# A change to a kernel

A Trainium2 kernel in raw Bass. Each change is traced through the code before it is run; then its result is given, and at the end why.

## The inputs

The reference program's inputs, by name, type and shape:

~~~text
x: float32 [64, 64, 128]
ctx_1024: float32 [64, 64, 128]
g_xattn: float32 [2]
g_ffn: float32 [2]
L0_xattn_Wq: float32 [128, 128]
L0_xattn_Wk: float32 [128, 128]
L0_xattn_Wv: float32 [128, 128]
L0_xattn_Wo: float32 [128, 128]
L0_ffn_ln1_w: float32 [2, 128]
L0_ffn_ln1_b: float32 [2, 128]
L0_ffn_ln2_w: float32 [2, 128]
L0_ffn_ln2_b: float32 [2, 128]
L0_ffn_wq: float32 [2, 128, 128]
L0_ffn_wk: float32 [2, 128, 128]
L0_ffn_wv: float32 [2, 128, 128]
L0_ffn_wo: float32 [2, 128, 128]
L0_ffn_bq: float32 [2, 128]
L0_ffn_bk: float32 [2, 128]
L0_ffn_bv: float32 [2, 128]
L0_ffn_bo: float32 [2, 128]
L0_ffn_gate_w: float32 [2, 128, 8]
L0_ffn_gate_b: float32 [2, 8]
L0_ffn_e_w1: float32 [2, 8, 128, 512]
L0_ffn_e_b1: float32 [2, 8, 512]
L0_ffn_e_w2: float32 [2, 8, 512, 128]
L0_ffn_e_b2: float32 [2, 8, 128]
L1_xattn_Wi_w: float32 [8, 384]
L1_xattn_Wi_b: float32 [8]
L1_xattn_Wf_w: float32 [8, 384]
L1_xattn_Wf_b: float32 [8]
L1_xattn_gn_w: float32 [128]
L1_xattn_gn_b: float32 [128]
L1_ffn_weight_int8: int8 [128, 128]
L1_ffn_weight_scale: float32 [128, 1]
L1_ffn_bias: float32 [128]
~~~

## The kernel

This version passes the check below. Parts that the changes do not touch are left out, as marked.

~~~python
from contextlib import ExitStack
import concourse.bass as bass
from concourse import mybir
P = 128
NSEQ, SEQ, D = 64, 64, 128
TOK = NSEQ * SEQ
NT = TOK // P
SPT = P // SEQ
HEADS, HD = 16, 8
MH, MHD = 8, 16
NE, DFF = 8, 512
CH = DFF // P
BLK = 512
NB = TOK // BLK
SUB = BLK // P
LAYERS = 2
# ... lines 17 to 41 left out
GROUP = 2
NGROUP = NT // GROUP
LAND = 3
LEAD = GROUP + LAND
AHEAD = GROUP + 5
RING = 8
ACT_GROUPS = 4
HALF = NT // 2
# ... lines 50 to 95 left out
def straight(steps, hooks=(), n=NT):
    hooks = dict(hooks)
    for i in range(n + max(step[0] for step in steps)):
        if i in hooks:
            hooks[i]()
        for step in steps:
            t = i - step[0]
            if 0 <= t < n:
                step[1](t, t % 2, *(t % buffers for buffers in step[2:]))
# ... lines 105 to 141 left out
def build(nc, A, out):
    with ExitStack() as ctx:
# ... lines 144 to 151 left out
        x_res = sb("x_res", [P, NT * D])
        inner_all = sb("inner_all", [P, TOK + QN])
        h_all = sb("h_all", [P, TOK + QN])
        inner, h_t = inner_all[:, 0:TOK], h_all[:, 0:TOK]
# ... lines 156 to 158 left out
        wx = sb("wx", [P, 4, D])
        V_END = VBUFS * SPT * HEADS * (HD + 1)
        W_END = V_END + LAYERS * 4 * D
# ... lines 162 to 166 left out
        wself = shared[:, V_END:W_END].rearrange("p (l k d) -> p l k d", l=LAYERS, k=4)
# ... lines 168 to 182 left out
        tg = sb("tg", [P, 4])
# ... lines 184 to 187 left out
        ones_row = sb("ones_row", [1, P])
# ... lines 189 to 200 left out
        before = sb("before", [NSEQ, NSEQ])
# ... lines 202 to 225 left out
        obias = sb("obias", [P, LAYERS, D])
# ... lines 227 to 254 left out
        yts = sb("yts", [P, 2, P])
# ... lines 256 to 304 left out
        csum = sb("csum", [P, NT, MH])
# ... lines 306 to 327 left out
        ps_o = psum("ps_o", 512)
        ps_xa = psum("ps_xa", 1024)
        ps_x, ps_a = ps_xa[:, 0:512], ps_xa[:, 512:1024]
        ps_v = psum("ps_v", 512)
# ... lines 332 to 348 left out
        S = {n: sem(n) for n in names.split()}
# ... lines 350 to 361 left out
        CROSS, SELF0, PRE0, SELF1, PRE1, MLSTM = (k * NT for k in range(6))
# ... lines 363 to 372 left out
        CHUNK = NT // NCHUNK
# ... lines 374 to 428 left out
        def _(sp):
# ... lines 430 to 481 left out
            sp.wait_ge(S["xn_ready"], PRE0 + NT)
# ... lines 483 to 495 left out
            def fill_rhs(g):
                sp.dma_start(rhs_all[0:ROWS_IN, g * HALF:(g + 1) * HALF, :],
                             rhs_const[0:ROWS_IN, :, :].rearrange("p h n -> p (h n)").unsqueeze(1)
                             .to_broadcast([ROWS_IN, HALF, MH * SEQ])).then_inc(filled[g], 16)
            def fill_lhs(g):
                sp.dma_start(lhs_all[0:ROWS_IN, g * HALF * P:(g + 1) * HALF * P].rearrange("p (t c) -> p t c", c=P),
                             lhs_const[0:ROWS_IN, :].unsqueeze(1).to_broadcast([ROWS_IN, HALF, P])).then_inc(filled[g], 16)
# ... lines 503 to 522 left out
        def _(pool):
# ... lines 524 to 537 left out
            def head_mask(buf, hh, hd, width, rows_):
                for part_no in range(P // rows_):
                    part = buf[part_no * rows_:(part_no + 1) * rows_, :, :]
# ... lines 541 to 549 left out
            def routing_constants():
# ... lines 551 to 553 left out
                for half in range(2):
                    part = causal[half * 64:(half + 1) * 64, :, :]
                    select(part, [[0, 8], [-1, SEQ]], 0, 1, ALU.is_ge, NEG)
                fresh(pool.memset(causal_o[:, :, :], 0.0))
                for r in range(ROWGROUPS):
                    part = causal_o[r * 32:(r + 1) * 32, :, :]
                    select(part, [[0, KM_HEADS], [-1, SEQ]], 32 * ((r + 1) % 2), 1, ALU.is_ge, NEG)
# ... lines 561 to 577 left out
            def other_constants():
# ... lines 579 to 587 left out
                for s_ in range(SPT):
                    part = lhs_const[:, s_ * SEQ:(s_ + 1) * SEQ]
                    select(part, [[-1, SEQ]], 0, 1, ALU.not_equal, 1.0)
                    for j in range(TERMS):
                        select(part, [[0, SEQ]], -(ROW_M + SPT * j + s_), 1, ALU.not_equal, -1.0)
# ... lines 593 to 604 left out
                fresh(pool.iota(dump_col[:, :], pattern=[[0, NQUAD], [SEQ, QUAD]], base=TOK, channel_multiplier=0,
                                allow_small_or_imprecise_dtypes=True))
                fresh(pool.iota(col_off[:, :], pattern=[[0, NQUAD], [-SEQ, QUAD]], base=-TOK, channel_multiplier=SEQ,
                                allow_small_or_imprecise_dtypes=True))
                fresh(pool.memset(inner_all[:, TOK:TOK + QN], 0.0))
                fresh(pool.memset(h_all[:, TOK:TOK + QN], 0.0))
                CONSTS.append(n[0])
            def kbd_step(base):
                def fn(t, par):
                    pool.wait_ge(S["qk_ready"], base + t + 1)
                    for g in range(SPT):
                        i = pool.tensor_tensor(km[:, par, g, :, :],
                                               kts[:, par, g:g + 1, :].to_broadcast([P, KM_HEADS, SEQ]),
# ... lines 618 to 620 left out
            def inner_step(t, par):
                at = tile(inner, t)
                pool.tensor_tensor(at, tile(x_res, t), rstd[:, bass.ds(t, 1)].to_broadcast([P, D]), ALU.mult
# ... lines 624 to 626 left out
                pool.tensor_tensor(at, at, nbias[:, bass.ds(t, 1)].to_broadcast([P, D]), ALU.add
                                   ).then_inc(S["inner_ready"], 1)
                pool.wait_ge(S["inner_ready"], t + 1)
                pool.sem_inc(S["scores_begun"], 1)
                pool.tensor_tensor(at, at, obias[:, 0, :], ALU.add).then_inc(S["bias_added"], 1)
            def normalise(t, par):
                pool.wait_ge(S["rstd_ready"], CH_SELF1 + t // GROUP + 1)
# ... lines 634 to 645 stand in the diff
            def gather(t):
                seen(pool, S["turn_tr"], t + 1 - XBUFS)
                pool.indirect_dma_start(xg[:, t % XBUFS, :], None, x_d,
                                        bass.IndirectOffsetOnAxis(row_from[:, t:t + 1], 0)
                                        ).then_inc(xg_loaded[t % XBUFS], 16)
            def fetch(t, par):
# ... lines 652 to 661 left out
            pool.tensor_copy(slot_of[:, :, :], slot[:, :, :]).then_inc(S["slots_cast"], 1)
            pool.wait_ge(S["rows_known"], 1)
            pool.wait_ge(S["xa_stored"], 16)
            for t in range(NTURN):
                gather(t)
# ... lines 667 to 673 stand in the diff
                pool.tensor_copy(w2s[:, par, :].unsqueeze(1), w2[:, bass.ds(e, 1), :, :].rearrange("p e c d -> p e (c d)")
                                 ).then_inc(S["w2s_ready"], 1)
            pool.wait_ge(S["ffn_w_loaded"], 16 * 4)
            pool.wait_ge(S["tables_ready"], 1)
            def quad_rows(t, par):
                seen(pool, S["quad_hid"], t - 1)
                for g in range(QUAD):
                    q = pool.value_load(col_of[0:1, bass.ds(QUAD * t + g, 1)], min_val=0, max_val=TOK + QN - SEQ)
                    i = pool.tensor_copy(hs[:, par, g * SEQ:(g + 1) * SEQ], h_all[:, bass.ds(q, SEQ)])
                i.then_inc(S["hs_ready"], 1)
            pool.wait_ge(S["pre_sb"], 2 * NB)
            pipeline(pool, [(0, quad_rows), (1, second_weights)], NQUAD, 2)
            def operands(t, par, slot):
# ... lines 687 to 689 left out
                pool.tensor_tensor(km16[:, par, :, 2:4, :],
                                   h_t[:, bass.ds(t * P, P)].rearrange("p (s k) -> p s k", s=SPT).unsqueeze(2)
                                   .to_broadcast([P, SPT, 2, SEQ]),
                                   kmask4[:, 2:4, :].unsqueeze(1).to_broadcast([P, SPT, 2, SEQ]), ALU.mult)
# ... lines 694 to 703 left out
            x3 = x_res[:, :].rearrange("p (t d) -> p t d", d=D)
            pool.wait_ge(S["x_updated"], UPD["m"] + NCH)
            for q in range(NCH):
                pool.wait_ge(S["nbias_ready"], 3 + NCHUNK)
                pool.wait_ge(S["xn_ready"], NORM1 + (q + 1) * CHT)
                pool.tensor_tensor(x3[:, q * CHT:(q + 1) * CHT, :], x3[:, q * CHT:(q + 1) * CHT, :],
                                   rowb[:, R_B1:R_B1 + D].unsqueeze(1).to_broadcast([P, CHT, D]), ALU.add
                                   ).then_inc(S["biased"], 1)
            pool.wait_ge(S["biased"], NCH)
            def finish(t, par):
                pool.wait_ge(S["o1_ready"], t + 1)
                pool.tensor_tensor(x_res[:, bass.ds(t * QW, QW)], o1[:, par, :], x_res[:, bass.ds(t * QW, QW)], ALU.add
# ... lines 716 to 718 left out
        def _(act):
# ... lines 720 to 726 left out
            copied(wx[:, :, :].rearrange("p a d -> p (a d)"), ps_s[:, 0:4 * D])
            copied(rowb[:, 512:532], ps_v[:, 0:20])
            act.wait_ge(S["setup_copied"], 2)
            nc.scalar.activation(tg[:, :], rowb[:, R_G:R_G + 4], ACT.Tanh).then_inc(S["setup_copied"], 1)
            nc.scalar.preload_act_table_set("natural_log_exp_and_others")
            def take_over(t):
                seat = ps_a[:, 2 * P:4 * P]
                moves = {8: [(vec_t[:, :], seat[:, 0:78]), (wg_t[:, :, :], seat[:, 80:112].rearrange("p (a d) -> p a d", a=2)),
                             (w8t[:, :], seat[:, P:2 * P])],
                         9: [(rowb[:, 0:256], seat)], 10: [(rowb[:, 256:512], seat)],
                         11: [(obias[:, :, :].rearrange("p l d -> p (l d)"), seat)]}
                for dst, src in moves.get(t, ()):
                    nc.scalar.copy(dst, src).then_inc(S["setup_copied"], 1)
            def evac_t(base, l, vk, both):
                def fn(t, par):
                    act.wait_ge(S["xt_ready"], TB[base] + t + 1)
                    seen(act, S["v_proj"], ATT[base] + t)
                    if vk is None:
                        i = nc.scalar.copy(xcts[:, par, :, :].rearrange("p a k -> p (a k)"), ps_x[:, 0:2 * P])
                    else:
                        i = nc.scalar.activation(xts[:, par, :], ps_x[:, 0:P], ACT.Identity,
                                                 bias=vec(vk + 1, l), scale=vec(vk, l))
# ... lines 749 to 777 left out
            def exp_step(base):
                def fn(t, par):
                    act.wait_ge(S["shifted_ready"], ATT[base] + t + 1)
                    for half in range(2):
                        part = slice(512 * half, 512 * half + 512)
# ... lines 783 to 785 left out
            def evac_pt(base, half):
                def fn(t, par):
                    act.wait_ge(S["pt_ready"], 2 * ATT[base] + 2 * t + 1 + half)
                    nc.scalar.copy(probs_t[:, par, 512 * half:512 * half + 512], ps_v[:, :]).then_inc(S["pts_ready"], 1)
                return fn
            def evac_yt(base):
                def fn(t, par):
                    act.wait_ge(S["yt_ready"], ATT[base] + t + 1)
                    nc.scalar.copy(yts[:, par, :], ps_o[:, 2 * P:3 * P]).then_inc(S["yts_ready"], 1)
# ... lines 795 to 799 left out
            def pre_affine(g):
                act.wait_ge(S["pre_tr"], g + 1)
                seen(act, S["logits_ps"], g - 1)
                nc.scalar.activation(hx[:, g % 2, :], (ps_x, ps_a)[g % 2][:, :], ACT.Identity, bias=vec(3, 0),
                                     scale=vec(2, 0)).then_inc(S["pre_sb"], 1)
            def seq_affine(g):
                act.wait_ge(S["pre_tr"], NB + g + 1)
                nc.scalar.activation(h_t[:, g * BLK:(g + 1) * BLK], (ps_x, ps_a)[g % 2][:, :], ACT.Identity,
                                     bias=vec(3, 1), scale=vec(2, 1)).then_inc(S["pre_sb"], 1)
            def turn_affine(t, par):
                act.wait_ge(S["turn_tr"], t + 1)
                nc.scalar.activation(txs[:, par, :], (ps_x, ps_a)[par][:, 0:TURN], ACT.Identity, bias=vec(3, 0),
                                     scale=vec(2, 0)).then_inc(S["turn_x"], 1)
# ... lines 813 to 830 left out
            def route_exp(l, nr, nt):
# ... lines 832 to 835 left out
                nc.scalar.activation(e21[0:nr, 0:nt], e21[0:nr, 0:nt], ACT.Exp).then_inc(S["route_exp"], 1)
# ... lines 837 to 844 left out
            def act_onehots(n):
# ... lines 846 to 851 left out
                for a, j in enumerate(cols):
                    t = q + STRIDE * j
                    nc.scalar.activation(apart[:, n % 2, a, :], turn_col[:, :], ACT.Abs, bias=slot_half[:, c, t:t + 1],
                                         scale=-1.0).then_inc(S["apart_ready"], 1)
                act.wait_ge(S["apart_ready"], ACT_COLS * (n + 1))
                for a, j in enumerate(cols):
                    t = q + STRIDE * j
                    i = nc.scalar.activation(onehot_a[:, n % 2, j, :], apart[:, n % 2, a, :], ACT.Relu,
                                             bias=row_no[:, t:t + 1], scale=minus_row[:, t:t + 1])
# ... lines 861 to 870 left out
            straight([(0, group_root)] + attention(1, 1))
            def context_copy(g):
                act.wait_ge(S["cg_tr"], g + 1)
                nc.scalar.copy(ctx_t[:, g * BLK:(g + 1) * BLK], (ps_v, ps_o)[g % 2][:, :]).then_inc(S["cg_sb"], 1)
# ... lines 875 to 901 left out
            def m_norm(g):
                for t in range(g * SUB, (g + 1) * SUB):
                    nc.scalar.activation(tile(work, t), tile(x_res, t), ACT.Identity, bias=nbias[:, t:t + 1],
                                         scale=rstd[:, t:t + 1]).then_inc(S["xn_ready"], 1)
# ... lines 906 to 912 left out
            def softplus(g):
                part = gtmp[:, g * HALF:(g + 1) * HALF, :]
                act.wait_ge(S["gate_link"], g + 1)
                nc.scalar.activation(part, part, ACT.Exp).then_inc(S["gexp_ready"], 1)
                act.wait_ge(S["gexp_ready"], g + 1)
                nc.scalar.activation(part, part, ACT.Ln, bias=1.0).then_inc(S["gln_ready"], 1)
# ... lines 919 to 928 left out
            softplus(1)
            def queries(t, par):
                seen(act, S["scores_ready"], ATT["m"] + t - 1)
                for h in range(2):
                    i = nc.scalar.activation(km16[:, par, :, h, :], h_t[:, bass.ds(t * P, P)].rearrange("p (s k) -> p s k", s=SPT),
# ... lines 934 to 948 stand in the diff
            def square(t, par):
                act.wait_ge(S["cent_ready"], t + 1)
                seen(act, S["sqsum_ready"], t - 1)
                nc.scalar.activation(squares[:, par, :], tile(h_t, t), ACT.Square).then_inc(S["square_ready"], 1)
            pipeline(act, [(4, copy_col), (1, decay_exp), (5, square), (0, queries)])
            act.wait_ge(S["gve_ready"], 1)
            inverse_root(gtmp[:, :, :], lsig[:, :, :], lsig[:, :, :], scale=1.0 / MHD).then_inc(S["gstd_ready"], 1)
            for q in range(NCHUNK):
# ... lines 957 to 960 left out
                for t in range(a, b):
                    nc.scalar.activation(tile(inner, t), tile(x_res, t), ACT.Identity, bias=nbias[:, t:t + 1],
                                         scale=rstd[:, t:t + 1]).then_inc(S["xn_ready"], 1)
# ... lines 964 to 974 left out
        def _(pe):
            pe.wait_ge(S["pool_const"], CONSTS[0])
            pe.wait_ge(S["weights_loaded"], 16 * len(first_loads))
            def mm(o, a, b, start=True, stop=True):
                return nc.tensor.matmul(o, a, b, start=start, stop=stop, skip_group_check=True)
# ... lines 980 to 982 left out
            mm(ps_v[:, 0:20], ones_row[:, :], rows[:, 512:532]).then_inc(S["setup_t"], 1)
            pe.wait_ge(S["setup_copied"], 2)
            def keep_streaming(n):
                for _ in range(n):
                    mm(ps_s[:, 0:512], identb[:, :], causal[:, :, :].rearrange("p a b -> p (a b)"))
            def setup_piece(t):
                seat = ps_a[:, 2 * P:4 * P]
                if t == 8:
                    pe.wait_ge(S["dve_setup"], 2)
                    nc.tensor.transpose(seat[:, 0:78], vecs[:, :], ident[0:78, 0:78])
                    mm(seat[:, 80:96], wg_raw[:, 0, :], ident[0:16, 0:16])
                    mm(seat[:, 96:112], wg_raw[:, 1, :], ident[0:16, 0:16], True, False)
                    mm(seat[:, 96:112], wg_raw[:, 2, :], ident[0:16, 0:16], False, True)
                    nc.tensor.transpose(seat[:, P:2 * P], w8f[:, :], ident[:, :])
                elif t in (9, 10):
                    mm(seat, ones_row[:, :], rows[:, (t - 9) * 256:(t - 8) * 256])
                elif t == 11:
                    for l in range(LAYERS):
                        mm(seat[:, l * D:(l + 1) * D], vec(6, l).to_broadcast([P, P]), wself[:, l, 3, :], True, False)
                        mm(seat[:, l * D:(l + 1) * D], ones_row[:, :], rows[:, R_BO + l * D:R_BO + (l + 1) * D],
# ... lines 1003 to 1009 left out
            def transposes(base, nbase):
                def fn(t, par):
                    seen(pe, S["vbd_ready"], ATT[base] + t - 1)
                    pe.wait_ge(S["xn_ready"], nbase + t + 1)
                    nc.tensor.transpose(ps_x[:, 0:P], xn[:, par, :], ident[:, :]).then_inc(S["xt_ready"], 1)
                return fn
            def project(base, l):
                w = (lambda k: wx[:, k, :]) if l is None else (lambda k: wself[:, l, k, :])
                def fn(t, par):
                    pe.wait_ge(S["xts_ready"], TB[base] + t + 1)
                    if l is None and isinstance(t, int):
                        setup_piece(t)
                    mm(ps_a[:, P:2 * P], w(1), xts[:, par, :] if l is not None else cts[:, par, :])
                    mm(ps_a[:, 0:P], w(0), xts[:, par, :]).then_inc(S["proj_ready"], 1)
                return fn
            def project_v(base, l):
                w = (lambda k: wx[:, k, :]) if l is None else (lambda k: wself[:, l, k, :])
                def fn(t, par):
                    src = xts[:, par, :] if l is not None else cts[:, par, :]
                    wv = w(2).rearrange("p (j g d) -> p g j d", g=2, d=HD)
                    for s in range(SPT):
                        for g in range(2):
                            at = 2 * P + s * SEQ
                            i = mm(ps_x[64 * g:64 * g + 64, at:at + SEQ].rearrange("p (j d) -> p j d", d=HD),
# ... lines 1034 to 1036 left out
            def scores(base, masked):
                def fn(t, par):
# ... lines 1039 to 1041 left out
                    for half in range(2 if masked else 0):
                        for s in range(SPT):
                            for r in range(ROWGROUPS):
                                rows_, c = slice(32 * r, 32 * r + 32), 32 + 32 * r - 32 * half
                                mm(ps_h[64 * s:64 * s + 64, r, 0:KM_HEADS * SEQ], ident_pad[rows_, c:c + SEQ],
                                   (causal[rows_, 0:KM_HEADS, :] if half == r % 2 else causal_o[rows_, :, :])
                                   .rearrange("p a b -> p (a b)"), half == 0, False)
                    for s in range(SPT):
                        for r in range(ROWGROUPS):
                            rows_ = slice(32 * r, 32 * r + 32)
                            i = mm(ps_h[64 * s:64 * s + 64, r, 0:KM_HEADS * SEQ], qts[rows_, par, s * SEQ:(s + 1) * SEQ],
# ... lines 1053 to 1055 left out
            def transpose_probs(base, half):
                def fn(t, par):
                    pe.wait_ge(S["probs_ready"], 2 * ATT[base] + 2 * t + 1 + half)
                    seen(pe, S["pts_ready"], 2 * ATT[base] + 2 * t + half)
                    for q in range(HEADS // 4):
                        j = HEADS // 4 * half + q
                        i = nc.tensor.transpose(ps_v[:, q * P:(q + 1) * P], probs[:, par, j * P:(j + 1) * P], ident[:, :])
                    i.then_inc(S["pt_ready"], 1)
                return fn
            def weigh(base):
                def fn(t, par, slot):
                    seen(pe, S["x_updated"], UPD[base] + t)
                    for j in range(HEADS // 2):
                        if j == HEADS // 4:
                            pe.wait_ge(S["pts_ready"], 2 * ATT[base] + 2 * t + 2)
                        for s in range(SPT):
                            i = mm(ps_o[64 * s:64 * s + 64, j * 2 * (HD + 1):(j + 1) * 2 * (HD + 1)],
# ... lines 1073 to 1075 left out
                return fn
            def transpose_y(base):
                def fn(t, par):
                    pe.wait_ge(S["y_ready"], ATT[base] + t + 1)
                    nc.tensor.transpose(ps_o[:, 2 * P:3 * P], y[:, par, :], ident[:, :]).then_inc(S["yt_ready"], 1)
                return fn
# ... lines 1082 to 1088 stand in the diff
                return [(L_SCORES, scores(base, l is not None)),
                        (L_OUT, transpose_y(base)), (L_WEIGH, transpose_probs(base, 0)), (2, project(base, l)),
                        (1, ctx_transpose(base)) if l is None else None, (1, transposes(base, nbase)),
                        (L_OUT, out_project(base, l)), (L_WEIGH, transpose_probs(base, 1)), (2, project_v(base, l)),
                        (L_WEIGH, weigh(base), VBUFS)]
            def pre_transpose(g):
                pe.wait_ge(S["xn_ready"], PRE0 + (g + 1) * SUB)
                seen(pe, S["pre_sb"], g - 1)
                for q in range(SUB):
                    i = nc.tensor.transpose((ps_x, ps_a)[g % 2][:, q * P:(q + 1) * P], tile(h_t, g * SUB + q), ident[:, :])
                i.then_inc(S["pre_tr"], 1)
            def seq_transpose(g):
                pe.wait_ge(S["xn_ready"], PRE1 + (g + 1) * SUB)
                seen(pe, S["pre_sb"], NB + g - 1)
                for q in range(SUB):
# ... lines 1104 to 1106 left out
            def pre_logits(g):
                pe.wait_ge(S["pre_sb"], g + 1)
                for q in range(SUB):
                    t = (g * SUB + q) % HALF
                    i = mm((ps_o, ps_v)[2 * g // NB][:, t * NE:(t + 1) * NE + PAD], hx[:, g % 2, q * P:(q + 1) * P], gate_wide[:, :], False, True)
                i.then_inc(S["logits_ps"], 1)
            def ranks():
                pe.wait_ge(S["mask_ready"], 3)
                row_total = rank[:, :, NT - 1]
                mm(ps_a[:, 0:NE], lower[:, :], row_total)
                mm(ps_x[:, 0:NE], ones_b[:, :], row_total).then_inc(S["rank_ps"], 1)
            def invert(k):
                pe.wait_ge(S["onehots_ready"], k + 1)
                pe.wait_ge(S["act_onehots"], k + 1)
                for j in range(COLS):
                    i = mm(ps_v[:, 0:NTURN], onehot_b[:, k % 4, j, :], onehot_a[:, k % 2, j, :],
# ... lines 1123 to 1127 left out
            def turn_hidden(t, par):
                pe.wait_ge(S["turn_x"], t + 1)
                pe.wait_ge(S["turn_w1"], t + 1)
                for c in range(CH):
                    i = mm((ps_s, ps_t)[par][:, c * TURN:(c + 1) * TURN], tw1s[:, par, c * P:(c + 1) * P], txs[:, par, :])
                i.then_inc(S["turn_hid"], 1)
            def turn_second(t, par, slot_):
                pe.wait_ge(S["turn_gelu"], t + 1)
                if isinstance(t, int):
                    pe.wait_ge(S["turn_w2"], t + 1)
                    seen(pe, S["turn_y"], t - 1)
                for c in range(CH):
                    i = mm((ps_o, ps_v)[par][:, 0:D], gels[:, par, c * TURN:(c + 1) * TURN],
# ... lines 1141 to 1145 left out
            for bank in (ps_o, ps_v):
                mm(bank[:, 0:wide * NE].rearrange("p (t e) -> p t e", e=NE), ones_row[:, :],
                   rows[:, R_GB0:R_GB0 + NE].unsqueeze(1).to_broadcast([1, wide, NE]), True, False)
# ... lines 1149 to 1162 left out
            pipeline(pe, [step for step in attention(1, 1, SELF1) if step])
            def context_group(g):
                pe.wait_ge(ctx_loaded[g // (NB // 2)], 8 * NT + 16)
                seen(pe, S["cg_sb"], g - 1)
                for q in range(SUB):
# ... lines 1168 to 1186 left out
            mm(ps_a[0:NSEQ, 0:NE], hmean[:, :], gatew[:, 1, :]).then_inc(S["seqlog_ready"], 1)
            pe.wait_ge(S["route_link"], ROUTE_COUNTS)
            mm(ps_a[0:NSEQ, 0:NE], before[:, :], counts[:, :])
            mm(ps_a[:, NE:2 * NE], ones_seq[:, :], counts[:, :]).then_inc(S["place_ps"], 1)
# ... lines 1191 to 1193 left out
            pe.wait_ge(S["place_link"], 1)
            mm(ps_x[:, 2 * PLACES:2 * PLACES + NSEQ], b2w[:, :], cw_t[:, :]).then_inc(S["place_ps"], 1)
            pe.wait_ge(S["place_link"], PLACE_TABLES)
# ... lines 1197 to 1201 left out
            def quad_hidden(t, par):
                pe.wait_ge(S["hs_ready"], t + 1)
# ... lines 1204 to 1207 left out
            def quad_second(t, par):
# ... lines 1209 to 1211 left out
                for c in range(CH):
                    i = mm((ps_o, ps_v)[par][:, 0:QN], w2s[:, par, c * D:(c + 1) * D], gels[:, par, c * QN:(c + 1) * QN],
# ... lines 1214 to 1219 left out
            for g in range(2):
                mm(ps_t[:, 512 * g:512 * g + wide * 16].rearrange("p (t n) -> p t n", n=16), ones_row[:, :],
                   rows[:, R_GI:R_GI + 16].unsqueeze(1).to_broadcast([1, wide, 16]), True, False)
            pe.wait_ge(S["quad_added"], NQUAD)
            for b in range(NB):
                seen(pe, S["rows_added"], b - 1)
                for k in range(SUB):
                    c = (b * SUB + k) * P
                    i = nc.tensor.transpose(ps_s3[:, b % 2, k * P:(k + 1) * P], inner[:, c:c + P], ident[:, :])
                i.then_inc(S["rows_ps"], 1)
                context_gates(b)
            def x_group(g):
                if g < ACT_GROUPS:
                    pe.wait_ge(S["xn_ready"], MLSTM + (g + 1) * SUB)
                else:
                    pe.wait_ge(S["xd_ready"], (g + 1 - ACT_GROUPS) * SUB)
                seen(pe, S["xg_sb"], g - 1)
                for q in range(SUB):
# ... lines 1238 to 1240 left out
            def x_gates(g):
                pe.wait_ge(S["xg_sb"], g + 1)
                for t in range(g * SUB, (g + 1) * SUB):
# ... lines 1244 to 1249 left out
            def turn_inputs(g):
                pe.wait_ge(S["gi_ready"], g + 1)
                nc.tensor.transpose(ps_o[:, g * P:(g + 1) * P], flat(gates_i, g), ident[:, :]).then_inc(S["at_ps"], 1)
            def turn_forgets(g):
                pe.wait_ge(S["lsig_ready"], g + 1)
                nc.tensor.transpose(ps_v[:, g * P:(g + 1) * P], flat(lsig, g), ident[:, :]).then_inc(S["csum_ps"], 1)
            def turn_maxes(g):
                pe.wait_ge(S["nm_ready"], g + 1)
                nc.tensor.transpose(ps_v[:, (2 + g) * P:(3 + g) * P], nm_t[:, g, :], ident[:, :]).then_inc(S["mt_ps"], 1)
# ... lines 1259 to 1269 left out
            turn_maxes(0)
            keep_streaming(12)
            turn_forgets(1)
            def decay_step(t, par):
                if isinstance(t, int) and t in (0, 7):
                    pe.wait_ge(am_spread[t // 7], STORED[2 + t // 7] + 16 * SPREADS)
                seen(pe, S["d_ready"], t - 1)
                mm(ps_t[:, par * 512:(par + 1) * 512], lhs_all[0:ROWS_IN, bass.ds(t * P, P)],
                   rhs_all[0:ROWS_IN, bass.ds(t, 1), :].rearrange("p a n -> p (a n)")).then_inc(S["a_ready"], 1)
            def scores16(t, par):
                pe.wait_ge(S["qcopy_ready"], t + 1)
                pe.wait_ge(S["kbd_ready"], ATT["m"] + t + 1)
                seen(pe, S["ctil_ready"], t - 1)
                pe.sem_inc(S["scores_begun"], 1)
                for s in range(SPT):
                    for r in range(2):
                        h_ = slice(64 * r, 64 * r + 64)
# ... lines 1287 to 1301 stand in the diff
                        a = h * (MHD + 1)
                        i = mm((ps_o, ps_v)[par][r, a:a + VCOLS], ctil[r, par, h * SEQ:(h + 1) * SEQ], v17[r, slot, a:a + VCOLS])
                i.then_inc(S["o_ready"], 1)
            pipeline(pe, [(3, weigh16, DUPS), (0, decay_step), (1, scores16)], unroll=8)
            pe.wait_ge(S["amax_ready"], 1)
            nc.tensor.transpose(ps_a[0:1, 0:P], amax[:, :], ident[:, :]).then_inc(S["amrow_ps"], 1)
            pe.wait_ge(S["scale_ready"], 1)
            mm(ps_v[:, 0:1], ones_row[:, :], am1[:, 0:1]).then_inc(S["scale_ps"], 1)
# ... lines 1310 to 1315 left out
            def q8_product(t, par):
                pe.wait_ge(S["q8t_ready"], t + 1)
                seen(pe, S["o1_ready"], t - 1)
                for v in range(QT):
                    i = mm((ps_o, ps_v)[par][:, v * D:(v + 1) * D], q8t[:, par, v * P:(v + 1) * P], w8t[:, :])
# ... lines 1321 to 1324 left out
        def _(dve):
# ... lines 1326 to 1333 left out
            def row_means(k, need, a=0, b=NT, twice=False, done="bn_done"):
# ... lines 1335 to 1340 left out
                c = slice(a, b)
# ... lines 1342 to 1353 left out
            def row_rstd(k, a=0, b=NT, twice=False, bias=False):
                c = slice(a, b)
# ... lines 1356 to 1362 left out
            def quarter_bias(q):
                c = slice(q * CHUNK, (q + 1) * CHUNK)
# ... lines 1365 to 1367 left out
            def norm_step(src, base, tb, scale):
                def fn(t, par):
                    if isinstance(t, int):
                        seen(dve, S["xt_ready"], TB[tb] + t - 1)
                    V.tensor_scalar(xn[:, par, :], tile(src, t), mean[:, bass.ds(t, 1)], scale[:, bass.ds(t, 1)],
                                    ALU.subtract, ALU.mult).then_inc(S["xn_ready"], 1)
# ... lines 1374 to 1380 left out
            def shift_step(base):
                def fn(t, par):
                    dve.wait_ge(S["max_ready"], ATT[base] + t + 1)
                    V.tensor_tensor(shifted[:, par, :].rearrange("p (r h k) -> p r h k", r=ROWGROUPS, k=SEQ), ps_h4,
                                    rowmax[:, par, :].rearrange("p (r h) -> p r h", r=ROWGROUPS).unsqueeze(3)
                                    .to_broadcast([P, ROWGROUPS, KM_HEADS, SEQ]), ALU.subtract
                                    ).then_inc(S["shifted_ready"], 1)
                return fn
            def y_step(base):
                def fn(t, par):
                    dve.wait_ge(S["o_ready"], ATT[base] + t + 1)
                    o3_ = ps_o[:, 0:HEADS * (HD + 1)].rearrange("p (h d) -> p h d", h=HEADS)
                    V.reciprocal(recip[:, par, :].unsqueeze(2), o3_[:, :, HD:HD + 1]).then_inc(S["recip_ready"], 1)
                    dve.wait_ge(S["recip_ready"], ATT[base] + t + 1)
                    V.tensor_tensor(y[:, par, :].rearrange("p (h d) -> p h d", h=HEADS), o3_[:, :, 0:HD],
                                    recip[:, par, :].unsqueeze(2).to_broadcast([P, HEADS, HD]), ALU.mult
                                    ).then_inc(S["y_ready"], 1)
                return fn
# ... lines 1399 to 1406 stand in the diff
            def attention(base, src, dst, nbase, norm, scale):
                return [(L_OUT + 1, sums_step(dst, "x_updated", UPD[base])), (L_OUT, y_step(base)),
                        (L_SCORES, max_step(base)), (0, norm_step(src, nbase, base, norm)),
                        (L_OUT, add_step(base, dst, scale)), (L_SCORES, shift_step(base))]
            def first_choices():
                k = [0]
# ... lines 1413 to 1416 left out
                for h in range(2):
                    t_ = slice(h * HALF, (h + 1) * HALF)
                    scored = (ps_o, ps_v)[h][:, 0:HALF * NE].rearrange("p (t e) -> p t e", e=NE)
                    def wide(v):
                        return v[:, t_].unsqueeze(2).to_broadcast([P, HALF, NE])
# ... lines 1422 to 1446 left out
            def best_two():
# ... lines 1448 to 1452 left out
                r = slice(0, NSEQ)
                lg, c1, c2 = logits[r, 0:1, :], cw[r, 0:1, :], oneh[r, 0:1, :]
                def wide(v):
                    return v[r, 0:1].unsqueeze(2).to_broadcast([NSEQ, 1, NE])
# ... lines 1457 to 1477 left out
            def pre_norm(g):
                for t in range(g * SUB, (g + 1) * SUB):
                    V.tensor_scalar(tile(h_t, t), tile(inner, t), mean[:, t:t + 1], rstd[:, t:t + 1],
                                    ALU.subtract, ALU.mult).then_inc(S["xn_ready"], 1)
            def seq_norm(g):
                if g >= 2:
                    dve.wait_ge(S["pre_tr"], NB + g - 1)
                for q in range(SUB):
                    t = g * SUB + q
                    V.tensor_scalar(xw[:, g % 2, q * P:(q + 1) * P], tile(inner, t), mean[:, t:t + 1], rstd[:, t:t + 1],
                                    ALU.subtract, ALU.mult).then_inc(S["xn_ready"], 1)
# ... lines 1489 to 1493 left out
            def find_slots():
# ... lines 1495 to 1538 left out
                V.tensor_scalar(row_from[:, :], ps_v[:, 0:NTURN], float(HALF_ROW), None, ALU.add).then_inc(S["rows_known"], 1)
# ... lines 1540 to 1562 left out
            def x_sums(a, b):
                for q in range(4):
                    part = range(max(a, q * (NT // 4)), min(b, (q + 1) * (NT // 4)))
# ... lines 1566 to 1572 left out
            V.tensor_scalar(coef[:, 0:1], tg[:, 0:1], ROW0_PAIRS, None, ALU.mult).then_inc(S["dve_setup"], 1)
# ... lines 1574 to 1580 left out
            chained(dve, [attention("x", x_res, x_res, CROSS, rstd, coef[:, 0:1]),
                          attention(0, x_res, inner, SELF0, rstd_twice, 1.0)],
# ... lines 1583 to 1596 left out
            V.tensor_scalar(rowb[:, 0:2 * D], rowb[:, 0:2 * D], tg[:, 1:2], None, ALU.mult).then_inc(S["dve_setup"], 1)
            V.tensor_scalar(rowb[:, 2 * D:4 * D], rowb[:, 2 * D:4 * D], tg[:, 3:4], None, ALU.mult
# ... lines 1599 to 1608 left out
            def fetched_stats(t, par):
                dve.wait_ge(S["second_done"], t + 1)
                V.bn_stats(stats[:, t, :], tile(inner, t)).then_inc(S["row_done"], 1)
                dve.wait_ge(S["row_done"], t + 1)
                V.bn_aggr(aggr[:, t, :], stats[:, t, :]).then_inc(S["stats_done"], 1)
            sums_, y_, max_, _, add_, shift_ = attention(1, inner, inner, SELF1, rstd, 1.0)
            straight([(LAND, combine_first)] + later([y_, max_], LEAD) + [(LAND, combine_second), (LAND, fetched_stats)]
                     + later([sums_, add_, shift_], LEAD))
# ... lines 1617 to 1629 left out
            def make_tables():
                k = [0]
                def link(i):
                    k[0] += 1
                    i.then_inc(S["place_link"], 1)
                    dve.wait_ge(S["place_link"], k[0])
                dve.wait_ge(S["place_ps"], 2)
                link(V.tensor_copy(cw_t[:, :], ps_o[0:NE, 0:NSEQ]))
# ... lines 1638 to 1645 left out
                link(V.tensor_tensor(chosen_place[:, :, :], chosen[:, :, :],
                                     place_base[:, :].unsqueeze(1).to_broadcast([NSEQ, 2, NE]), ALU.mult))
# ... lines 1648 to 1650 left out
                                         ALU.is_equal, ALU.mult))
                    link(V.scalar_tensor_tensor(at_place[:, 1, c, :], place_no[:, :], place[:, c:c + 1], col_off[:, :],
                                                ALU.is_equal, ALU.mult))
                assert k[0] == PLACE_TABLES
                link(V.tensor_tensor(past[:, :, :], pair_no[:, :, :],
# ... lines 1656 to 1671 stand in the diff
                                   ps_x[:, 2 * PLACES:2 * PLACES + NSEQ].unsqueeze(2).to_broadcast([P, NSEQ, SEQ])))
                dve.wait_ge(S["tables_ready"], 1)
            make_tables()
            def add_quad(t, par):
                q = [dve.value_load(col_of[0:1, bass.ds(QUAD * t + g, 1)], min_val=0, max_val=TOK + QN - SEQ)
                     for g in range(QUAD)]
                dve.wait_ge(S["quad_out"], t + 1)
                seen(dve, S["quad_added"], t)
                for g in range(QUAD):
                    i = V.scalar_tensor_tensor(inner_all[:, bass.ds(q[g], SEQ)], (ps_o, ps_v)[par][:, g * SEQ:(g + 1) * SEQ],
# ... lines 1682 to 1686 left out
            def add_rows(b):
                dve.wait_ge(S["rows_ps"], b + 1)
                c = slice(b * BLK, (b + 1) * BLK)
                V.scalar_tensor_tensor(x_res[:, c], ps_s3[:, b % 2, :], tg[:, 2:3], x_res[:, c], ALU.mult, ALU.add
                                       ).then_inc(S["rows_added"], 1)
            def block_sums(b):
                dve.wait_ge(S["rows_added"], b + 1)
                for t in range(b * SUB, (b + 1) * SUB):
                    V.bn_stats(stats[:, t, :], tile(x_res, t)).then_inc(S["bn_done"], 1)
            def m_norm(g):
                for t in range(g * SUB, (g + 1) * SUB):
                    V.tensor_scalar(tile(work, t), tile(x_res, t), mean[:, t:t + 1], rstd[:, t:t + 1],
                                    ALU.subtract, ALU.mult).then_inc(S["xd_ready"], 1)
            def m_bias(g):
                if g < ACT_GROUPS:
                    dve.wait_ge(S["xn_ready"], MLSTM + (g + 1) * SUB)
                else:
                    dve.wait_ge(S["xd_ready"], (g + 1 - ACT_GROUPS) * SUB)
                xg3 = x_res[:, g * BLK:(g + 1) * BLK].rearrange("p (t d) -> p t d", d=D)
                V.tensor_tensor(xg3, xg3, rowb[:, R_GNB:R_GNB + D].unsqueeze(1).to_broadcast([P, SUB, D]), ALU.add
# ... lines 1707 to 1731 left out
            def gates_in(g):
                t_ = slice(g * HALF, (g + 1) * HALF)
# ... lines 1734 to 1740 left out
            def log_gates(g):
                t_ = slice(g * HALF, (g + 1) * HALF)
# ... lines 1743 to 1745 left out
            def running(g):
                dve.wait_ge(S["csum_ps"], g + 1)
                gate_step(V.tensor_tensor_scan(cs_t, again[:, 0, :], ps_v[:, g * P:(g + 1) * P], 0.0, ALU.mult, ALU.add))
# ... lines 1749 to 1788 left out
                V.tensor_reduce(head_sum[:, par, :], o[:, :, 0:MHD], AXX, ALU.add).then_inc(S["sum_ready"], 1)
# ... lines 1790 to 1799 left out
            def head_norms():
# ... lines 1801 to 1811 left out
                dve.wait_ge(S["emd_ready"], 1)
# ... lines 1813 to 1820 left out
                def apply(q):
                    part = gtmp[:, q * CHUNK:(q + 1) * CHUNK, :].rearrange("p t h -> p (t h)")
# ... lines 1823 to 1844 left out
            def largest(q):
                dve.wait_ge(S["xn_ready"], NORM1 + (q + 1) * CHT)
# ... lines 1847 to 1859 left out
            V.reciprocal(xscale[:, 1:2], ps_v[:, 0:1]).then_inc(S["fin_link"], 1)
            V.tensor_copy(xscale[:, 0:1], ps_v[:, 0:1]).then_inc(S["fin_link"], 1)
# ... lines 1862 to 1897 left out
~~~

## The check

Each version is built for the chip and then run in the instruction-level simulator with its race detector on. The run must end, and the outputs must be finite and agree with the reference within bounds. A version can fail by a data race, a semaphore race, a deadlock, NaN or inf, wrong values, a read of memory that it has not written, or a refusal by the build. The simulator fills memory that was never written with NaN and refuses most reads of bytes that still belong to an earlier tile. The race detector takes semaphore waits and drains, with what follows from them, as order. Queue order serves between TensorE's matmuls and transposes, except in the row-tile case below; on another engine it does not order a compute instruction's write after an earlier compute instruction's read, whatever the distance. It also counts as data races, when nothing orders them, two engines on one PSUM bank and 32-partition quadrant, reads included; two matmuls from different row tiles of one tiling mode into one bank and quadrant; and two Pool instructions in which different Q7 cores both read or both write the same 16 partitions, the cores being counted from each operand's start partition. A wait on an engine's compute instruction covers its earlier compute instructions. Most reads of SBUF or PSUM bytes last written under another tensor's name are refused, padding included.

## Change 1, to the kernel above

~~~diff
--- before.py
+++ after.py
@@ -634,12 +634,6 @@
                 seen(pool, S["xt_ready"], TB[1] + t - 1)
                 pool.tensor_scalar(xn[:, par, :], tile(inner, t), aggr[:, t, 0:1], rstd[:, t:t + 1],
                                    ALU.subtract, ALU.mult).then_inc(S["xn_ready"], 1)
-            def four_biases(t, par):
-                if t % SUB == SUB - 1:
-                    pool.wait_ge(S["xn_ready"], SELF1 + t + 1)
-                    part = inner[:, (t + 1 - SUB) * D:(t + 1) * D].rearrange("p (a d) -> p a d", d=D)
-                    pool.tensor_tensor(part, part, obias[:, 1:2, :].to_broadcast([P, SUB, D]), ALU.add
-                                       ).then_inc(S["bias_added"], SUB)
             def kbd_after_scores(t, par):
                 pool.wait_ge(S["scores_ready"], ATT[1] + t)
                 kbd_step(ATT[1])(t, par)
@@ -667,7 +661,7 @@
             pool.wait_ge(S["turn_out"], NTURN)
             for b in range(XBUFS):
                 pool.wait_ge(y_stored[b], 16 * len(range(b, NTURN, XBUFS)))
-            straight([(LEAD, normalise), (AHEAD, kbd_after_scores), (AHEAD - 1, four_biases), (0, fetch)])
+            straight([(LEAD, normalise), (AHEAD, kbd_after_scores), (0, fetch)])
             def second_weights(t, par):
                 seen(pool, S["quad_out"], t - 1)
                 e = pool.value_load(expert_of[0:1, bass.ds(t, 1)], min_val=0, max_val=NE - 1)
@@ -934,15 +928,15 @@
                                              ACT.Copy, scale=kmask4[:, h, 0:1])
                 i.then_inc(S["kbd_ready"], 1)
             def decay_exp(t, par):
-                if isinstance(t, int) and t == 1:
-                    act.wait_ge(S["mt_ps"], 2)
-                    nc.scalar.activation(csum[:, :, :].rearrange("p t h -> p (t h)"), ps_v[:, 2 * P:4 * P], ACT.Exp, scale=-1.0
-                                         ).then_inc(S["emd_ready"], 1)
                 act.wait_ge(S["a_ready"], t + 1)
                 seen(act, S["ctil_ready"], t - 1)
                 nc.scalar.activation(probs[:, par, 0:512], ps_t[:, par * 512:(par + 1) * 512], ACT.Exp).then_inc(S["d_ready"], 1)
             def copy_col(t, par):
                 act.wait_ge(S["o_ready"], ATT["m"] + t + 1)
+                if isinstance(t, int) and t == 1:
+                    act.wait_ge(S["mt_ps"], 2)
+                    nc.scalar.activation(csum[:, :, :].rearrange("p t h -> p (t h)"), ps_v[:, 2 * P:4 * P], ACT.Exp, scale=-1.0
+                                         ).then_inc(S["emd_ready"], 1)
                 o = (ps_o, ps_v)[par][:, 0:MH * (MHD + 1)].rearrange("p (h d) -> p h d", h=MH)
                 nc.scalar.copy(norm_col[:, bass.ds(t, 1), :].rearrange("p a h -> p (a h)").unsqueeze(2), o[:, :, MHD:MHD + 1]
                                ).then_inc(S["col_ready"], 1)
@@ -1082,7 +1076,9 @@
             def out_project(base, l):
                 def fn(t, par):
                     pe.wait_ge(S["yts_ready"], ATT[base] + t + 1)
-                    mm(ps_o[:, 3 * P:4 * P], yts[:, par, :], wx[:, 3, :] if l is None else wself[:, l, 3, :]
+                    if l == 1:
+                        mm(ps_o[:, 3 * P:4 * P], ones_row[:, :], obias[0:1, l, :], True, False)
+                    mm(ps_o[:, 3 * P:4 * P], yts[:, par, :], wx[:, 3, :] if l is None else wself[:, l, 3, :], l != 1, True
                        ).then_inc(S["outp_ready"], 1)
                 return fn
             def attention(base, l, nbase):
@@ -1287,15 +1283,15 @@
                         i = mm((ps_s3, ps_xa3)[par][64 * s:64 * s + 64, r, 0:4 * SEQ], qts[h_, par, s * SEQ:(s + 1) * SEQ],
                                km16[h_, par, s, :, :].rearrange("p h k -> p (h k)"))
                 i.then_inc(S["scores_ready"], 1)
-                if isinstance(t, int) and t == 0:
-                    turn_maxes(1)
             def weigh16(t, par, slot):
-                if isinstance(t, int) and t == 1:
+                if isinstance(t, int) and t == 3:
                     pe.wait_ge(S["emd_ready"], 1)
                 pe.wait_ge(S["ctil_ready"], t + 1)
                 pe.wait_ge(S["vb16_ready"], t + 1)
                 seen(pe, S["cent_ready"], t - 1)
                 pe.sem_inc(S["scores_begun"], 1)
+                if isinstance(t, int) and t == 1:
+                    turn_maxes(1)
                 for h in range(MH):
                     for s in range(SPT):
                         r = slice(64 * s, 64 * s + 64)
@@ -1399,8 +1395,8 @@
             def add_step(base, dst, scale):
                 def fn(t, par):
                     dve.wait_ge(S["outp_ready"], ATT[base] + t + 1)
-                    if base != "x":
-                        dve.wait_ge(S["bias_added"], base * NT + t + 1)
+                    if base == 0:
+                        dve.wait_ge(S["bias_added"], t + 1)
                     V.scalar_tensor_tensor(tile(dst, t), ps_o[:, 3 * P:4 * P], scale, tile(dst, t), ALU.mult, ALU.add
                                            ).then_inc(S["x_updated"], 1)
                 return fn
@@ -1656,16 +1652,20 @@
                                      upto_b[0:1, NE:2 * NE].unsqueeze(1).to_broadcast([1, NQUAD, NE]), ALU.is_ge))
                 link(V.tensor_reduce(expert_f[:, :], past[:, :, 0:NE - 1], AXX, ALU.add))
                 link(V.tensor_copy(expert_of[:, :], expert_f[:, :]))
+                quarter = TOK // 4
+                def residual(q):
+                    c = slice(q * quarter, (q + 1) * quarter)
+                    V.scalar_tensor_tensor(x_res[:, c], inner[:, c], tg[:, 2:3], x_res[:, c], ALU.mult, ALU.add
+                                           ).then_inc(S["place_link"], 1)
+                    k[0] += 1
+                residual(0)
                 dve.wait_ge(S["place_ps"], 4)
                 link(V.tensor_copy(place_w[:, :], ps_x[:, 0:PLACES]))
                 V.tensor_tensor(col_of[:, :], ps_x[0:1, PLACES:2 * PLACES], dump_col[:, :], ALU.add
                                 ).then_inc(S["tables_ready"], 1)
-                quarter = TOK // 4
-                for q in range(4):
-                    c = slice(q * quarter, (q + 1) * quarter)
-                    V.scalar_tensor_tensor(x_res[:, c], inner[:, c], tg[:, 2:3], x_res[:, c], ALU.mult, ALU.add
-                                           ).then_inc(S["place_link"], 1)
-                k[0] += 4
+                dve.wait_ge(S["hs_ready"], 2)
+                for q in range(1, 4):
+                    residual(q)
                 dve.wait_ge(S["place_link"], k[0])
                 dve.wait_ge(S["place_ps"], 3)
                 link(V.tensor_copy(inner[:, :].rearrange("p (q i) -> p q i", i=SEQ),
~~~

### Trace

1. Diff, in order.
 - Pool: `four_biases` is removed, with its wait on `xn_ready`, its write of `inner` and its increments of `bias_added` by SUB. The `straight` list loses that step.
 - ACT: the exp from `ps_v[:, 2P:4P]` into `csum` (waits `mt_ps` 2, increments `emd_ready`) moves from `decay_exp` t=1 to `copy_col` t=1.
 - PE `out_project`: for l=1 a K=1 matmul of `ones_row` and `obias[0:1, 1, :]` opens the group in `ps_o[:, 3P:4P]`.
 - PE: `turn_maxes(1)` moves from `scores16(0)` to `weigh16(1)`. The `emd_ready` wait moves from t=1 to t=3.
 - DVE `add_step`: `bias_added` is waited for only at base 0.
 - DVE `make_tables`: `residual(0)` moves before the `place_ps` 4 wait. A wait for `hs_ready` 2 precedes residuals 1 to 3.

2. Bias values. `obias` is made at setup piece 11 by `vec(6, l).to_broadcast([P, P])` times `wself[:, l, 3, :]`, plus `ones_row` times a row. Every output partition therefore holds the same row, and row 0 represents them all. ones^T times row 0 yields the bias on all 128 partitions. `add_step` for base 1 has scale 1.0, so `inner` receives projection plus bias. `normalise` previously read `inner` before the bias was added, because `four_biases` waited for `xn_ready` through that tile, so its input is unchanged.

3. Flags. For l=1 the K=1 matmul has start True, stop False; the next has start `l != 1` = False, stop True. The Trainium skill's PSUM page says that the first clears the bank's bits and sets its own columns', so the second adds. No matmul comes between them. For l None or 0 the start stays True. The weigh output at columns 0:144 and the transpose at 2P:3P lose only bits, as they already did under the old start=True.

4. Is the new read legal and ordered? `obias` and `ones_row` are both allocated through plain `sb(name, shape)`, both operands start at partition 0, and the contraction is 1. A K=1 matmul beside K=128 matmuls into one bank already exists in `setup_piece` 11. `weigh` uses 128-row operands, another tiling mode, and the 32-row operands of `scores` go to `ps_h`. ACT wrote `obias` in `take_over(11)`. PE's later `yts_ready` waits are on later ACT instructions, which cover that copy.

5. `ps_o` against DVE. `out_project(t)` waits `yts_ready`, itself after `y_ready`, so DVE's y reads have ended. The new matmul sits behind the same wait. The next `weigh` has `seen(pe, S["x_updated"], ...)`.

6. `bias_added` now ends at NT from the base 0 pass: `inner_step` gives one per tile, and the printed waiter asks at most (NT-1)+1 = 32. No printed waiter needs more. Does DVE's write of `inner` still follow Pool's read? `outp_ready` derives from `xt_ready`, which PE issues after Pool's `xn_ready`. That closes the write-after-read.

7. Gate maxima, first trips on PE, offsets weigh16 3, decay 0, scores 1. i=0: decay 0. i=1: decay 1, scores 0. i=3: weigh 0 into `ps_o`. i=4: weigh 1, where `turn_maxes(1)` waits `nm_ready` 2 and transposes into `ps_v[:, 3P:4P]`, then the matmuls write columns 0:167. i=6: weigh 3 waits `emd_ready` 1. Columns 2P:4P survive weigh 1.

8. Columns 0:167 of `ps_v` held the `csum_ps` transposes read by DVE's `running`. The old guard was `emd_ready`. The new one is `nm_ready` 2, which follows running(1) for the second half; it precedes both the transpose and the weigh matmuls. That write is ordered.

9. `weigh16(0)` now comes before any PE wait for `nm_ready` 2, and `ps_o` columns 0:256 held `turn_inputs`' transposes. Can DVE still be reading them? `weigh16(0)` waits `ctil_ready` 1. ctil multiplies PSUM scores, which Pool cannot read, so its natural producer is DVE, and a wait covers DVE's earlier instructions. Whether the second half's scan precedes ctil 0 in DVE's program is in left-out lines; nothing printed shows a late placement.

10. ACT against DVE on `ps_v` at t=1. `copy_col` waits `o_ready` only and then reads the bank. DVE reads the same bank for `head_sum`, and the detector counts two readers. Since the starting version passes with only that ACT wait, DVE must wait for `col_ready`. The exp sits between the `o_ready` wait and the copy that increments `col_ready`, so the same wait covers it. PE next writes `ps_v` at weigh 3, after `emd_ready`.

11. Is t=1 in `copy_col` a Python int? ACT's offsets are 4, 1, 5, 0, so it falls at i=5. The pipeline helper is left out. With parity fixed, a prologue of 5 would have to round up to an even 6, which contains i=5. On PE, `t in (0, 7)` with offset 0 and unroll 8 shows that the prologue reaches past 7 although the largest offset is 3, so it rounds up. t=3 at i=6 is inside 8. Were i=5 a register trip, `emd_ready` would never rise and weigh 3 would hang; this is the riskiest count, and rounding closes it.

12. Cycle check. weigh 3 (PE i=6) needs `copy_col(1)` (ACT i=5), which needs `o_ready` of weigh 1 (PE i=4). ACT's earlier steps up to i=4 need decay 3, before PE's i=6. No cycle. `csum` is consumed in `head_norms` after `emd_ready`.

13. `make_tables`: `residual` increments `place_link` and k by 1; the following `link` waits for both. The totals are 1+1+3, before 1+4, so the final wait matches. PE's `PLACE_TABLES` wait is for a value reached before `residual(0)`. `inner` is overwritten only after `place_link` k and `place_ps` 3. `x_res` is updated once per quarter.

14. `hs_ready` 2. Pool waits `ffn_w_loaded`, `tables_ready`, `pre_sb` 2*NB, then runs quad_rows 0 and, at i=1, quad_rows 1 ahead of second_weights 0. `seen(quad_hid, 0)` asks for nothing. `tables_ready` 1 comes from the `col_of` add issued before DVE's new wait, and `pre_sb` comes from ACT work already needed by the logits. Nothing printed on the way to `hs_ready` 2 needs residuals 1 to 3, so no loop forms.

15. Weighing: no fault follows from printed lines. The riskiest access is the ACT exp from `ps_v` beside DVE's reading, closed by `o_ready` before it and `col_ready` after it; next are the static prologue and DVE's unseen order in step 9. The forecast is that the run passes.

Verdict before the run: it passes the check (chance of passing: 80 in 100).

### Result

The version passed the check. It also gave the right result on a Trainium2 chip.

## Why change 1 passed

A near version failed with a data race:

~~~text
PsumBankConflict: PSUM bank conflict (core 0): DVE READ(ps_v) and the earlier Activation READ(ps_v) both use PSUM bank 7, partitions 0-31, and nothing orders them: the earlier instruction is Activation instruction #1727 and engine DVE is only synchronized with Activation instructions through #1726.
Prior Instruction I-4367 : ACT Activation wait:S[mt_ps]>=2 out=[dt.float32@csum_set:[[256, 128], [1, 256]]] in=[dt.float32@ps_v_set+256:[[512, 128], [1, 256]], 0, -1, 0] func=ActivationFunctionType.Exp  update:S[emd_ready]++1
[cut]
~~~

From that version to this one:

~~~diff
--- before.py
+++ after.py
@@ -934,11 +934,11 @@
             def copy_col(t, par):
                 act.wait_ge(S["o_ready"], ATT["m"] + t + 1)
-                o = (ps_o, ps_v)[par][:, 0:MH * (MHD + 1)].rearrange("p (h d) -> p h d", h=MH)
-                nc.scalar.copy(norm_col[:, bass.ds(t, 1), :].rearrange("p a h -> p (a h)").unsqueeze(2), o[:, :, MHD:MHD + 1]
-                               ).then_inc(S["col_ready"], 1)
                 if isinstance(t, int) and t == 1:
                     act.wait_ge(S["mt_ps"], 2)
                     nc.scalar.activation(csum[:, :, :].rearrange("p t h -> p (t h)"), ps_v[:, 2 * P:4 * P], ACT.Exp, scale=-1.0
                                          ).then_inc(S["emd_ready"], 1)
+                o = (ps_o, ps_v)[par][:, 0:MH * (MHD + 1)].rearrange("p (h d) -> p h d", h=MH)
+                nc.scalar.copy(norm_col[:, bass.ds(t, 1), :].rearrange("p a h -> p (a h)").unsqueeze(2), o[:, :, MHD:MHD + 1]
+                               ).then_inc(S["col_ready"], 1)
             def square(t, par):
                 act.wait_ge(S["cent_ready"], t + 1)
~~~

The tightest place is PSUM tensor `ps_v` at t=1. There ACT's moved exp reads `ps_v[:, 2 * P:4 * P]`, while DVE reads the weigh output in the same bank. The checker counts two engines on one bank and quadrant as a conflict, reads included, and the Trainium skill's PSUM page reports that ScalarE and VectorE reads collide on trn2 as well.

This version issues the exp after `act.wait_ge(S["o_ready"], ATT["m"] + t + 1)` and before the `nc.scalar.copy(norm_col...)` that increments `col_ready`. A DVE wait on that copy also covers ACT's earlier exp. DVE's wait itself is in left-out lines.

The near version issued the copy first and the exp after it. Its message says DVE was synchronized with Activation "only ... through #1726" while the exp was #1727. #1726 is likely the copy carrying `col_ready`. The exp, with `wait:S[mt_ps]>=2`, then lay one instruction past what DVE had waited for, in bank 7. Swapping the two closes it.

On PE, `turn_maxes(1)` writes columns 384:512 before weigh 1 writes 0:167, and the next weigh into `ps_v`, t=3, waits for `emd_ready`.

The trace in hindsight. The forecast was right. Step 10 decided it: the exp "sits between the `o_ready` wait and the copy that increments `col_ready`". The near version's message supports its inference that DVE waits for `col_ready`.

Step 8 takes the ordering of `nm_ready` after `running(1)` from left-out lines; step 9 rested on the unseen producer of ctil and DVE's program order; step 11 inferred the rounding of the prologue from `t in (0, 7)`. The pass settles these for the checker: no conflict was found on `ps_o` or `ps_v`, and the run ended, so `emd_ready` did rise. Step 4's cover of `obias` held too.

To carry over. When a PSUM read is moved on one engine, check that it is still ordered against the other reader of that bank and quadrant, as here by being issued before the compute instruction whose semaphore that reader waits for, and that it comes after the wait that orders the bank's last writer; two readers on different engines on one bank and quadrant count as a conflict when nothing orders them.
